# A change to a kernel

A Trainium2 kernel in raw Bass for eight cores. Each change is traced through the code before it is run; then its result is given, and at the end why.

## The kernel

This version passes the check below. Parts that the changes do not touch are left out, as marked.

~~~python
from contextlib import ExitStack
import numpy as np
import concourse.bass as bass
from concourse import mybir
FP32 = mybir.dt.float32
BF16 = mybir.dt.bfloat16
ALU = mybir.AluOpType
ACT = mybir.ActivationFunctionType
AX = mybir.AxisListType
P = 128
CORES = 8
BATCH, SEQ_LEN, DIM = 16, 256, 128
SEQS = BATCH // CORES
# ... lines 14 to 16 left out
WARM = {
    "moe_start": 10, "moe_gate": 4, "moe_scaled": 5, "lin_start": 15, "lin_layer": 9,
    "loc_begin": {8: 4, 12: 13, 13: 2, 16: 15, 17: 1}, "loc_normed1": 5, "tail_normed": 8, "tail_up": 3,
    "tail_out": 1, "ssm_out": 11, "ssm_end": 2, "ssm_first": {0: 5, 9: 4, 10: 1, 12: 13},
# ... lines 21 to 32 left out
    def sem(self, name):
        kind = name.split("_")[0]
        if kind not in self.sems:
            self.sems[kind], self.sem_stacks[kind] = {}, self.stack.enter_context(ExitStack())
        if name not in self.sems[kind]:
            self.sems[kind][name] = self.sem_stacks[kind].enter_context(self.nc.semaphore(name))
        return self.sems[kind][name]
# ... lines 40 to 61 left out
def place_packs(k, groups, mem=None):
    for g in groups:
        k.packs[g] = k.sbuf(f"pack_{g}", list(k.dram[f"pack_{g}"].shape), FP32, mem)
        at = 0
        for n in PACKS[g]:
            shape = k.shapes[n]
            size = int(np.prod(shape[1:]))
# ... lines 69 to 72 left out
            k.const[n] = view
            at += size
def place(k):
    nc = k.nc
    k.psum = k.stack.enter_context(nc.psum_tensor("psum", [P, 8, 512], FP32))
# ... lines 78 to 81 left out
    k.ssm_pick = k.sbuf("ssm_pick", [P, 2 * SSM_STATE, P], BF16)
# ... lines 83 to 87 left out
    k.const = {}
    k.packs = {}
    place_packs(k, ("first", "loc", "ssm"))
    k.ident, k.loc_wa, k.loc_wf = k.const["ident"], k.const["loc_wa"], k.const["loc_wf"]
# ... lines 92 to 108 left out
def prepare_tables(k, pool, piece, pieces):
    nc, T, layers = k.nc, SEQ_LEN // P, k.shapes["loc_wa"][1]
    if piece == 0:
        pool.wait_ge(k.pack_loaded["loc"], 16)
    if piece < layers:
        for tab, const, by in ((k.rot_cos, "loc_cos", "loc_scale"), (k.rot_sin, "loc_sin", "loc_scale_swapped")):
            nc.gpsimd.tensor_tensor(tab[:, T * piece:T * (piece + 1)], k.const[const],
                                    k.const[by][:, piece:piece + 1].broadcast_to([P, T, 2, HEAD_DIM]), ALU.mult)
    if piece == 1:
# ... lines 118 to 123 stand in the diff
        nc.gpsimd.tensor_copy(k.ssm_pick[:, rows, :], k.const["ssm_pick"][:, rows].unsqueeze(2).broadcast_to([P, size, P]))
def keep_warm(k, pe, out, times):
    for _ in range(times):
        k.nc.tensor.matmul(out[:, 0:P], k.ident[:], k.ident[:], start=True, stop=True)
# ... lines 128 to 143 left out
        last = k.nc.vector.bn_stats(b.stats[:, j, :], tile(j))
    last.then_inc(b.stats_done, 1)
def norm_mean(k, dve, b, t):
    settle(dve, b.stats_done, t + 1)
    for j in range(b.tiles):
        last = k.nc.vector.bn_aggr(b.mv[:, j, :], b.stats[:, j, :])
    last.then_inc(b.mean_done, 1)
    dve.wait_ge(b.mean_done, t + 1)
    k.nc.vector.tensor_scalar(b.var_eps[:], b.mv[:, :, 1], EPS, None, ALU.add).then_inc(b.var_ready, 1)
# ... lines 153 to 155 left out
def norm_apply(k, dve, b, t, out, tile, done):
    dve.wait_ge(b.rstd_ready, t + 1)
    for j in range(b.tiles):
        last = k.nc.vector.tensor_scalar(out(j), tile(j), b.mv[:, j, 0:1], b.rstd[:, j:j + 1],
                                         ALU.subtract, ALU.mult)
    last.then_inc(*done)
def moe_stage(k, name, opening=False, follow=None):
    nc, psum, x = k.nc, k.psum, k.x
    wg, wu, wd = k.const["moe_wg"], k.const["moe_wu"], k.const["moe_wd"]
    gate_w, sel, rank = k.const["moe_gate"], k.moe_sel, k.const["moe_rank"]
    GT = 2
    GROUPS = TILES // GT
    W = GT * P
    C = MOE_CHUNKS
    with ExitStack() as mem:
        def sb(n, shape, dtype=FP32):
            return k.sbuf(f"{name}_{n}", shape, dtype, mem)
# ... lines 173 to 177 left out
        hT = sb("hT", [P, 2, W])
# ... lines 179 to 195 left out
        hT_ready = k.sem("moe_hT_ready")
# ... lines 197 to 210 left out
        def bank(u): return psum[:, 3 + u, 0:W]
        def onehot_bank(u): return psum[0:EXPERTS, 3 + u, W:2 * W]
        def gate_ps(s): return psum[:, 5 + s, 0:W]
        def up_ps(s): return psum[:, 5 + s, W:2 * W]
        MASK = psum[:, 7, 0:W]
        def tiles(ap, t):
            return ap[:, bass.ts(t, GT), :]
        def transpose_h(pe, t, u):
            pe.wait_ge(h_ready, t + 1)
            for j in range(GT):
                last = nc.tensor.transpose(bank(u)[:, j * P:(j + 1) * P], h[:, u, j, :], k.ident[:])
            last.then_inc(hT_in_psum, 1)
        def gate(pe, t, u):
            pe.wait_ge(hT_ready, t + 1)
            for j in range(GT):
                last = nc.tensor.matmul(bank(u)[:, j * EXPERTS:(j + 1) * EXPERTS],
                                        hT[:, u, j * P:(j + 1) * P], gate_w[:], start=True, stop=True)
            last.then_inc(logits_ready, 1)
        def transpose_scaled(pe, t, u):
            pe.wait_ge(hs_ready, t + 1)
            for j in range(GT):
                nc.tensor.transpose(bank(u)[:, j * P:(j + 1) * P], hs[:, u, j, :], k.ident[:])
# ... lines 233 to 246 left out
        def down(pe, t, u, c):
            pe.wait_ge(hid_ready, C * t + c + 1)
            for j in range(GT):
                last = nc.tensor.matmul(bank(u)[:, j * P:(j + 1) * P], hid[:, c % 2, j * P:(j + 1) * P],
# ... lines 251 to 254 left out
        def row_statistics(dve, t, u):
# ... lines 256 to 263 left out
            nc.vector.tensor_scalar(var_eps[:, u, :], mv[:, u, :, 1], EPS, None, ALU.add).then_inc(var_ready, 1)
        def normalize(dve, t, u):
            dve.wait_ge(rstd_ready, t + 1)
            for j in range(GT):
                last = nc.vector.tensor_scalar(h[:, u, j, :], x[:, bass.ts(GT * t + j, 1), :], mv[:, u, j, 0:1],
                                               rstd[:, u, j:j + 1], ALU.subtract, ALU.mult)
            last.then_inc(h_ready, 1)
        def choose(dve, t, u):
            dve.wait_ge(logits_ready, t + 1)
            logits = bank(u)[:, 0:GT * EXPERTS].rearrange("p (j e) -> p j e", e=EXPERTS)
            nc.vector.tensor_reduce(top[:, u, :], logits, AX.X, ALU.max).then_inc(top_ready, 1)
            dve.wait_ge(top_ready, t + 1)
            nc.vector.tensor_tensor(is_top[:, u], logits,
                                    top[:, u, :].unsqueeze(2).broadcast_to([P, GT, EXPERTS]),
                                    ALU.is_equal).then_inc(front[u], 1)
            dve.wait_ge(front[u], 3)
            nc.vector.tensor_tensor(ranked[:, u], is_top[:, u], rank[:], ALU.mult).then_inc(front[u], 1)
# ... lines 281 to 283 left out
            nc.vector.tensor_tensor(onehot[:, u], ranked[:, u],
                                    first[:, u, :].unsqueeze(2).broadcast_to([P, GT, EXPERTS]), ALU.is_equal)
            dve.wait_ge(tanh_ready, t + 1)
            nc.vector.tensor_scalar(rw[:, u, :], tanh[:, u, :], 0.5, 0.5, ALU.mult, ALU.add).then_inc(front[u], 1)
            dve.wait_ge(front[u], 6)
            for j in range(GT):
                last = nc.vector.tensor_scalar(hs[:, u, j, :], h[:, u, j, :], rw[:, u, j:j + 1], None, ALU.mult)
            last.then_inc(hs_ready, 1)
        def hidden(dve, t, u, c):
            s = c % 2
            dve.wait_ge(silu_ready, C * t + c + 1)
            nc.vector.tensor_tensor(su[:, s, :], silu[:, s, :], up_ps(s), ALU.mult).then_inc(su_ready, 1)
            dve.wait_ge(su_ready, C * t + c + 1)
            dve.wait_ge(mask_in_psum, C * t + c + 1)
            nc.vector.tensor_tensor(hid[:, s, :], su[:, s, :], MASK, ALU.mult).then_inc(hid_ready, 1)
        def add_result(dve, t, u):
            dve.wait_ge(out_ready, t + 1)
            nc.vector.scalar_tensor_tensor(tiles(x, t), bank(u).rearrange("p (j f) -> p j f", f=DIM), 0.5,
                                           tiles(x, t), ALU.mult, ALU.add).then_inc(x_done, 1)
        def copy_hT(act, t, u):
            act.wait_ge(hT_in_psum, t + 1)
            nc.scalar.activation(hT[:, u, :], bank(u), ACT.Copy).then_inc(hT_ready, 1)
# ... lines 306 to 308 left out
        def copy_hsT(act, t, u):
            act.wait_ge(hsT_in_psum, t + 1)
            nc.scalar.activation(hsT[:, u, :], bank(u), ACT.Copy)
            nc.scalar.activation(maskT[:, u, :], onehot_bank(u), ACT.Copy).then_inc(hsT_ready, 1)
        def silu_gate(act, t, c):
            act.wait_ge(up_done, C * t + c + 1)
            nc.scalar.activation(silu[:, c % 2, :], gate_ps(c % 2), ACT.Silu).then_inc(silu_ready, 1)
# ... lines 316 to 328 left out
        with nc.Block() as block:
# ... lines 330 to 359 left out
            def _(dve):
# ... lines 361 to 364 left out
                if opening:
                    dve.wait_ge(k.pack_loaded["first"], 16)
                    nc.vector.tensor_copy(k.moe_sel[:], k.const["moe_sel"]).then_inc(k.sel_ready, 1)
# ... lines 368 to 409 left out
def linear_attention_stage(k, name="lin"):
    nc, psum, x, y = k.nc, k.psum, k.x, k.y
    T = SEQ_LEN // P
    gamma, beta, bias = k.const["lin_gamma"], k.const["lin_beta"], k.const["lin_bias"]
    LAYERS = k.shapes["lin_w"][1]
    with ExitStack() as mem:
        def sb(n, shape):
            return k.sbuf(f"{name}_{n}", shape, FP32, mem)
        h = sb("h", [P, SEQS, T, DIM])
        hT = sb("hT", [P, SEQS, SEQ_LEN])
# ... lines 420 to 430 left out
        def sem(n):
            return k.sem(f"{name}_{n}")
        y_ready, h_ready, bias_added = sem("y_ready"), sem("h_ready"), sem("bias_added")
        hT_in_psum, hT_ready = sem("hT_in_psum"), sem("hT_ready")
# ... lines 435 to 442 left out
        def W_k(l): return k.const["lin_w"][:, l, DIM:2 * DIM]
        def W_v(l): return k.const["lin_w"][:, l, 2 * DIM:3 * DIM]
        def W_out(l): return k.const["lin_w"][:, l, 3 * DIM:4 * DIM]
        def part(s, bank, at, n): return psum[:, 4 * s + bank, at:at + n]
# ... lines 447 to 464 left out
        def project_q(pe, l, s):
            pe.wait_ge(hT_ready, unit(l, s) + 1)
            nc.tensor.matmul(q_ps(s), W_q(l), hT[:, s, :], start=True, stop=True).then_inc(q_in_psum, 1)
        def project_k(pe, l, s):
            for j in range(T):
                last = nc.tensor.matmul(k_ps(s)[:, tile(j)], hT[:, s, tile(j)], W_k(l), start=True, stop=True)
            last.then_inc(k_in_psum, 1)
        def project_v(pe, l, s):
            nc.tensor.matmul(v_ps(s), W_v(l), hT[:, s, :], start=True, stop=True).then_inc(v_in_psum, 1)
# ... lines 474 to 512 left out
        def scale_q(dve, l, s):
            dve.wait_ge(expq_in_psum, unit(l, s) + 1)
            dve.wait_ge(inv_k_ready, unit(l, s) + 1)
            for j in range(T):
                last = nc.vector.tensor_scalar(expq[:, s, j, :], expq_ps(s)[:, tile(j)], inv_k[:, s, j:j + 1], None, ALU.mult)
            last.then_inc(expq_ready, 1)
        def scale_M(dve, l, s):
            dve.wait_ge(MT_in_psum, unit(l, s) + 1)
            dve.wait_ge(inv_q_ready, unit(l, s) + 1)
            nc.vector.tensor_scalar(MT[:, s, :], MT_ps(s), inv_q[:, s, :], None, ALU.mult).then_inc(MT_ready, 1)
        def add_out(dve, l, s):
# ... lines 524 to 526 left out
            nc.vector.tensor_tensor(rows, out_ps(s).rearrange("p (j f) -> p j f", f=DIM), rows, ALU.add).then_inc(y_ready, 1)
        def copy_hT(act, l, s):
            act.wait_ge(hT_in_psum, unit(l, s) + 1)
            nc.scalar.activation(hT[:, s, :], hT_ps(s), ACT.Identity, bias=beta[:, l:l + 1], scale=gamma[:, l:l + 1])\
              .then_inc(hT_ready, 1)
        def exp_q(act, l, s):
            act.wait_ge(max_q_ready, unit(l, s) + 1)
            nc.scalar.activation(expq_T[:, s, :], q_ps(s), ACT.Exp, bias=neg_max_q[:, s, :], accum_out=sum_q[:, s, :])\
              .then_inc(exp_q_ready, 1)
        def exp_k(act, l, s):
            act.wait_ge(max_k_ready, unit(l, s) + 1)
            for j in range(T):
                last = nc.scalar.activation(expk[:, s, j, :], k_ps(s)[:, tile(j)], ACT.Exp, bias=neg_max_k[:, s, j:j + 1],
                                            accum_out=sum_k[:, s, j:j + 1])
            last.then_inc(exp_k_ready, 1)
        def copy_vT(act, l, s):
            act.wait_ge(v_in_psum, unit(l, s) + 1)
            nc.scalar.activation(vT[:, s, :], v_ps(s), ACT.Copy).then_inc(vT_ready, 1)
        def copy_G(act, l, s):
            act.wait_ge(G_in_psum, unit(l, s) + 1)
            nc.scalar.activation(G[:, s, :], G_ps(s), ACT.Copy).then_inc(G_ready, 1)
        def add_bias(pool, l, s):
            settle(pool, h_ready, unit(l, s) + 1)
            rows = y[:, rows_of(s), :]
            nc.gpsimd.tensor_tensor(rows, rows, bias[:, l:l + 1, :].broadcast_to([P, T, DIM]), ALU.add).then_inc(bias_added, 1)
        with nc.Block() as block:
            @block.tensor
            def _(pe):
                keep_warm(k, pe, hT_ps(0), WARM["lin_start"])
                for l in range(LAYERS):
                    keep_warm(k, pe, hT_ps(0), WARM["lin_layer"])
# ... lines 558 to 574 left out
            def _(dve):
# ... lines 576 to 605 left out
                for s in range(SEQS):
                    dve.wait_ge(y_ready, unit(LAYERS, s) + 1)
                    nc.vector.tensor_tensor(x[:, rows_of(s), :], x[:, rows_of(s), :], y[:, rows_of(s), :], ALU.add)
# ... lines 609 to 631 left out
SSM_INNER, SSM_STATE, SSM_RANK, SSM_TAPS = 256, 16, 16, 4
def state_space(k, name, mem):
    nc, psum, x = k.nc, k.psum, k.x
    GT = SEQ_LEN // P
    GROUPS = TILES // GT
    W = GT * P
    GS = W // SEQ_LEN
    C = SSM_INNER // P
    N = SSM_STATE
    PAD = SSM_TAPS - 1
    DEPTH = 4
# ... lines 643 to 657 stand in the diff
    high = sb("high", [P, W], BF16)
    rest = sb("rest", [P, W])
    dt_low = sb("dt_low", [SSM_RANK, W])
# ... lines 661 to 667 left out
    starts_zero = k.sem(f"{name}_starts_zero")
    padding_zero = k.sem(f"{name}_padding_zero")
    h_ready = k.sem(f"{name}_h_ready")
# ... lines 671 to 679 stand in the diff
    bc_ready = k.sem(f"{name}_bc_ready")
    low_ready = k.sem(f"{name}_low_ready")
    dt_in_psum = k.sem(f"{name}_dt_in_psum")
# ... lines 683 to 693 left out
    y_added = k.sem(f"{name}_y_added")
    y_left = k.sem(f"{name}_y_left")
    gated_ready = k.sem(f"{name}_gated_ready")
# ... lines 697 to 702 stand in the diff
    WARM_BANK = psum[:, 3, :]
    LEFT_AT = 8
    def drive_of(t, n):
        return DRIVE_BANK if t + 1 < GROUPS or n < LEFT_AT else drive[:, n % 2]
    def y_bank(c): return psum[:, 7, c * W:(c + 1) * W]
    def out_bank(t): return FA if t + 1 < GROUPS else b_bank(0)
    def ahead(t, u, nxt, m):
        return (t, u, m) if m < N else (nxt, 1 - u, m - N)
    def pe_front(pe, n, t, u):
        if n == 3:
            pe.wait_ge(h_ready, t + 1)
            for j in range(GT):
                last = nc.tensor.transpose(FB[:, j * P:(j + 1) * P], h[:, j, :], k.ident[:])
            last.then_inc(hT_in_psum, 1)
# ... lines 717 to 731 stand in the diff
        if n == 10:
            pe.wait_ge(bc_ready, t + 1)
            pe.wait_ge(low_ready, t + 1)
            for c, bank in enumerate((FA, FB)):
                last = nc.tensor.matmul(bank, w_dt[:, c * P:(c + 1) * P], dt_low[:], start=True, stop=True)
# ... lines 737 to 741 left out
    def pe_rows_ahead(pe, t, u, nxt, n):
        g, v, m = ahead(t, u, nxt, n + 2)
# ... lines 744 to 748 left out
        g, v, m = ahead(t, u, nxt, n + 1)
# ... lines 750 to 769 left out
        b_rows(0, 0)
        b_rows(0, 1)
        c_rows(0, 0)
    def pe_work(pe, t, u, nxt, prev, follow):
        for n in range(N):
            if nxt is not None:
                keep_warm(k, pe, WARM_BANK, WARM["ssm_first"].get(n, 0))
            pe_rows_ahead(pe, t, u, nxt, n)
            if n >= LAG:
                accumulate(pe, t, n - LAG, prev)
            elif prev is not None:
                accumulate(pe, prev, N + n - LAG, None)
            if n == OUT_AT and prev is not None:
                pe_out(pe, prev)
            if nxt is not None:
                pe_front(pe, n, nxt, 1 - u)
# ... lines 786 to 789 left out
    def dve_front(dve, n, t, u):
        def tile(j): return x[:, bass.ts(GT * t + j, 1), :]
        if n == 2:
            norm_statistics(k, dve, norm, t, tile)
# ... lines 794 to 812 stand in the diff
            dve.wait_ge(split_steps, 3 * t + 1)
            nc.vector.tensor_tensor(rest[64:P, :], FA[64:P, :], high[64:P, :], ALU.subtract).then_inc(split_steps, 1)
            dve.wait_ge(split_steps, 3 * t + 2)
# ... lines 816 to 819 left out
        if n == 13:
            dve.wait_ge(soft_ready, t + 1)
            nc.vector.tensor_tensor(dt[:, u], soft[:], soft_pos[:], ALU.add).then_inc(dt_ready, 1)
            dve.wait_ge(dt_ready, t + 1)
            nc.vector.tensor_tensor(dtu[:, u], dt[:, u], u_act[:, u], ALU.mult).then_inc(dtu_ready, 1)
    def dve_gate(dve, t, u):
        dve.wait_ge(y_added, DEPTH + N * (t + 1))
        for c in range(C):
            last = nc.vector.scalar_tensor_tensor(gated[:, c, :], u_act[:, u, c, :], skip[:, c:c + 1],
                                                  y_bank(c), ALU.mult, ALU.add)
        last.then_inc(y_left, 1)
    def pool_gate(pool, t, u):
        settle(pool, y_left, t + 1)
        nc.gpsimd.tensor_tensor(gated[:], gated[:], z_act[:, u], ALU.mult).then_inc(gated_ready, 1)
    def dve_out(dve, t):
        dve.wait_ge(out_in_psum, t + 1)
        group = x[:, bass.ts(t, GT), :]
        nc.vector.tensor_tensor(group, out_bank(t).rearrange("p (j f) -> p j f", f=DIM), group, ALU.add).then_inc(x_done, 1)
    def dve_drive(dve, t, u, n):
# ... lines 839 to 843 left out
        nc.vector.tensor_tensor(drive_of(t, n), dtu[:, u],
                                psum[:, 4 + n % 2:5 + n % 2, 0:W].broadcast_to([P, C, W]), ALU.mult).then_inc(drive_ready, 1)
    def dve_scan(dve, t, n):
# ... lines 847 to 850 left out
        nc.vector.tensor_tensor_scan(state[:, n % DEPTH].rearrange("p c w -> p (c w)"),
                                     decay[:, n % DEPTH].rearrange("p s l -> p (s l)"),
                                     drive_of(t, n).rearrange("p c w -> p (c w)"), 0.0, ALU.mult, ALU.add)\
          .then_inc(state_ready, 1)
    def dve_work(dve, t, u, nxt, prev, follow):
        for n in range(N):
            dve_scan(dve, t, n)
            g, v, m = ahead(t, u, nxt, n + 1)
# ... lines 859 to 865 left out
            if nxt is not None:
                dve_front(dve, n, nxt, 1 - u)
            else:
                if n == OUT_AT + 2:
                    settle(dve, x_done, 1)
                follow.dve(dve, n)
# ... lines 872 to 891 stand in the diff
            nc.scalar.activation(bc[0:64, u, :], FA[0:64, :], ACT.Copy).then_inc(low_ready, 1)
        if n == 12:
            act.wait_ge(dt_in_psum, t + 1)
            for c, bank in enumerate((FA, FB)):
                nc.scalar.activation(soft_pos[:, c, :], bank, ACT.Relu, bias=b_dt[:, c:c + 1])
                last = nc.scalar.activation(soft[:, c, :], bank, ACT.Abs, bias=b_dt[:, c:c + 1])
# ... lines 898 to 901 left out
            nc.scalar.activation(soft[:], soft[:], ACT.Ln, bias=1.0).then_inc(soft_ready, 1)
    def act_decay(act, t, u, n):
# ... lines 904 to 906 left out
        for c in range(C):
            last = nc.scalar.activation(decay[:, n % DEPTH, GS * c:GS * (c + 1), 1:SEQ_LEN],
# ... lines 909 to 911 left out
    def act_work(act, t, u, nxt, prev, follow):
        for n in range(N):
            act.wait_ge(c_in_psum, N * t + n + 1)
            act.wait_ge(read_ready, N * t + n + 1)
            nc.scalar.activation(c_row[:, n % DEPTH, :], C_BANK, ACT.Copy).then_inc(c_ready, 1)
            g, v, m = ahead(t, u, nxt, n + 1)
            if g is not None:
                act_decay(act, g, v, m)
            if nxt is not None:
                act_front(act, n, nxt, 1 - u)
# ... lines 922 to 926 left out
    def pool_work(pool, t, u, nxt, prev, follow):
        for n in range(N):
# ... lines 929 to 932 left out
            nc.gpsimd.tensor_tensor(read[:, s], state[:, s],
                                    c_row[:, s:s + 1, :].broadcast_to([P, C, W]), ALU.mult).then_inc(read_ready, 1)
            if n == GATE_AT and prev is not None:
                pool_gate(pool, prev, 1 - u)
            if nxt is not None:
                pool_front(pool, n, nxt, 1 - u)
            else:
                follow.pool(pool, n)
# ... lines 941 to 947 stand in the diff
        for t in range(GROUPS):
            yield t, t % 2, t + 1 if t + 1 < GROUPS else None, t - 1 if t > 0 else None
    def main(follow):
        nonlocal decay, drive, state, c_row, read, gated
        with ExitStack() as work:
            def sb(n, shape):
                return k.sbuf(f"{name}_{n}", shape, FP32, work)
            decay = sb("decay", [P, DEPTH, C * GS, SEQ_LEN])
# ... lines 956 to 960 left out
            with nc.Block() as block:
                @block.tensor
                def _(pe):
# ... lines 964 to 970 left out
                    keep_warm(k, pe, C_BANK, WARM["ssm_out"])
                    pe_out(pe, GROUPS - 1)
                    keep_warm(k, pe, C_BANK, WARM["ssm_end"])
# ... lines 974 to 1012 left out
def local_attention(k, name, mem):
    nc, psum, x, y = k.nc, k.psum, k.x, k.y
    T = SEQ_LEN // P
# ... lines 1016 to 1020 left out
    C = HID_CHUNKS
    mask, ident_bf = k.loc_mask, k.loc_ident
    shift, carry = k.const["loc_shift"], k.const["loc_carry"]
    ln_g, ln_b, b1, b2 = (k.const[f"loc_{n}"] for n in ("lng", "lnb", "b1", "b2"))
# ... lines 1025 to 1029 left out
    def sb(n, shape, dtype=FP32):
        return k.sbuf(f"{name}_{n}", shape, dtype, mem)
    hT = sb("hT", [P, SEQS, SEQ_LEN])
# ... lines 1033 to 1042 left out
    def sem(n):
        return k.sem(f"loc_{n}")
    edge_zero, x_done = sem("edge_zero"), sem("x_done")
    y_for_attn, y_for_ffn = sem("y_for_attn"), sem("y_for_ffn")
    hT_in_psum, hT_ready = sem("hT_in_psum"), sem("hT_ready")
# ... lines 1048 to 1063 left out
    HT = psum[:, 3, 0:SEQ_LEN]
    def qk_bank(j, b): return psum[:, 2 * j + b, :]
    def v_bank(j): return psum[:, j, :]
    def qkT_bank(j, b): return psum[:, (2 + b, b)[j], :]
    def score_bank(a): return psum[:, 4 + a, :]
    def o_bank(half): return psum[:, 4 + 2 * half, :]
    ATTN = psum[:, 5, 0:SEQ_LEN]
    def f_half(s, bank, half): return psum[:, 4 * s + bank, half * SEQ_LEN:(half + 1) * SEQ_LEN]
# ... lines 1072 to 1086 left out
    def project(pe, l, s, j, b):
        pe.wait_ge(hT_ready, 2 * (unit(l, s) + 1))
        nc.tensor.matmul(qk_bank(j, b), hT[:, s, j * P:(j + 1) * P], w_qkv(l)[:, b * INNER:(b + 1) * INNER],
                         start=True, stop=True).then_inc(qk_in_psum[b], 1)
    def project_v(pe, l, s, j):
        pe.wait_ge((by_sin_ready[0], square_ready[1])[j], T * unit(l, s) + 1)
        nc.tensor.matmul(v_bank(j), hT[:, s, j * P:(j + 1) * P], w_qkv(l)[:, QK:QK + INNER], start=True, stop=True)\
# ... lines 1094 to 1105 left out
    def scores(pe, l, s, half):
# ... lines 1107 to 1119 left out
        W = WINDOW
# ... lines 1121 to 1208 left out
    def unit_norm(dve, l, s, j, b):
# ... lines 1210 to 1213 left out
        nc.vector.scalar_tensor_tensor(half, inv_norm[:, s, j, of(b)].unsqueeze(2).broadcast_to([P, HEADS, HEAD_DIM]),
                                       INV_NORM_MAX, half, ALU.min, ALU.mult).then_inc(rot_ready[b], 1)
# ... lines 1216 to 1221 left out
    def divide(dve, l, s, a):
# ... lines 1223 to 1226 left out
        nc.vector.tensor_tensor(by_row(prob[:, a]), by_row(prob[:, a]),
                                inv_total[:, a, :].unsqueeze(2).broadcast_to([P, STEPS, P]),
                                ALU.mult).then_inc(prob_ready, 1)
    def add_attention(dve, l, s):
        dve.wait_ge(attn_in_psum, unit(l, s) + 1)
        rows = y[:, rows_of(s), :]
        nc.vector.tensor_tensor(rows, ATTN.rearrange("p (j f) -> p j f", f=DIM), rows, ALU.add).then_inc(y_for_ffn, 1)
    def ffn_statistics(dve, l, s):
# ... lines 1235 to 1245 left out
        nc.vector.tensor_scalar(f_var[:, s, :], f_mv[:, s, :, 1], EPS, None, ALU.add).then_inc(f_var_ready, 1)
# ... lines 1247 to 1253 left out
    def ffn_affine(dve, l, s):
        dve.wait_ge(fhT_in_psum, unit(l, s) + 1)
        nc.vector.tensor_scalar(fhT[:, s, :], f_half(s, 1, 0), ln_g[:, l:l + 1], ln_b[:, l:l + 1],
                                ALU.mult, ALU.add).then_inc(fhT_ready, 1)
    def hidden(dve, l, s, c):
        dve.wait_ge(gelu_ready, C * unit(l, s) + c + 1)
        nc.vector.scalar_tensor_tensor(hid[:, s, c, :], a_ps(s, c), b1[:, 2 * C * l + c:2 * C * l + c + 1],
                                       gelu[:, s, c, :], ALU.add, ALU.mult).then_inc(hid_ready, 1)
    def add_ffn(dve, l, s):
# ... lines 1263 to 1265 left out
        nc.vector.tensor_tensor(rows, f_half(s, 0, 1).rearrange("p (j f) -> p j f", f=DIM), rows,
                                ALU.add).then_inc(y_for_attn, 1)
    def shifted_copy(dst, src, done):
        H = DIM // 2
        nc.scalar.activation(dst[0:H, :], src[0:H, :], ACT.Copy).then_inc(done, 1)
        nc.scalar.activation(dst[H:DIM, 1:SEQ_LEN], src[H:DIM, 0:SEQ_LEN - 1], ACT.Copy).then_inc(done, 1)
    def copy_hT(act, l, s):
        act.wait_ge(hT_in_psum, unit(l, s) + 1)
        shifted_copy(hT[:, s, :], HT, hT_ready)
# ... lines 1275 to 1278 left out
    def copy_v(act, l, s, j):
        act.wait_ge(v_in_psum, T * unit(l, s) + j + 1)
        half = slice(WINDOW, P) if j == 0 else slice(0, WINDOW)
        nc.scalar.activation(v_mid[half, s, :], v_bank(j)[half, :], ACT.Copy)
        nc.scalar.activation(v[:, s, j, :], v_bank(j), ACT.Copy).then_inc(v_ready, 1)
    def copy_qkT(act, l, s, j, b):
        act.wait_ge(qkT_in_psum[b], T * unit(l, s) + j + 1)
        nc.scalar.activation((qT, kT)[b][:, s, :, j * P:(j + 1) * P],
                             qkT_bank(j, b).rearrange("p (c n) -> p c n", n=P), ACT.Copy).then_inc(qkT_ready[b], 1)
    def exponential(act, l, s, a):
        act.wait_ge(top_ready, STEPS * unit(l, s) + a + 1)
        for g in range(STEPS):
            cols = slice(g * P, (g + 1) * P)
            last = nc.scalar.activation(prob[:, a, cols], score_bank(a)[:, cols], ACT.Exp,
                                        bias=neg_top[:, a, g:g + 1], accum_out=total[:, a, g:g + 1])
        last.then_inc(exp_ready, 1)
    def copy_prob_T(act, l, s, a):
        act.wait_ge(prob_T_in_psum, STEPS * unit(l, s) + a + 1)
        nc.scalar.activation(prob_T[:, a, :], score_bank(a), ACT.Copy).then_inc(prob_T_ready, 1)
    def copy_oT(act, l, s, half):
        act.wait_ge(oT_in_psum, 2 * unit(l, s) + half + 1)
        after(act, attn_in_psum, unit(l, s))
        nc.scalar.activation(oT[:, HALF * half:HALF * (half + 1), :],
                             o_bank(half).rearrange("p (c n) -> p c n", n=SEQ_LEN), ACT.Copy).then_inc(oT_ready, 1)
    def gate(act, l, s, c):
        act.wait_ge(up_done, C * unit(l, s) + c + 1)
        i = 2 * C * l + C + c
        nc.scalar.activation(gelu[:, s, c, :], g_ps(s, c), ACT.Gelu, bias=b1[:, i:i + 1]).then_inc(gelu_ready, 1)
    def add_sin(pool, l, s, j, b):
# ... lines 1308 to 1310 left out
        nc.gpsimd.tensor_tensor(qk[:, j, half], qk[:, j, half], by_sin[:, j, half], ALU.add)\
# ... lines 1312 to 1319 left out
    def add_bias(pool, l, s):
        settle(pool, fh_ready, unit(l, s) + 1)
        rows = y[:, rows_of(s), :]
        nc.gpsimd.tensor_tensor(rows, rows, b2[:, l:l + 1, :].broadcast_to([P, T, DIM]), ALU.add).then_inc(bias_added, 1)
# ... lines 1324 to 1329 left out
    def finish(dve, s):
        dve.wait_ge(y_for_attn, SEQS * LAYERS + s + 1)
        nc.vector.scalar_tensor_tensor(x[:, rows_of(s), :], y[:, rows_of(s), :], 0.5, x[:, rows_of(s), :],
                                       ALU.mult, ALU.add).then_inc(x_done, 1)
# ... lines 1334 to 1345 left out
    def begin_dve(dve, n):
        if n == 6:
            nc.vector.memset(hT[DIM // 2:DIM, :, 0:1], 0.0).then_inc(edge_zero, 1)
# ... lines 1349 to 1390 left out
    def run(follow):
        nonlocal neg_top, total, inv_total, prob, prob_T, oT, f_stats, f_mv, f_var, f_rstd, fh, fhT, gelu, hid
        with ExitStack() as work:
            def sb(n, shape):
                return k.sbuf(f"{name}{1 if follow else 2}_{n}", shape, FP32, work)
# ... lines 1396 to 1409 left out
            with nc.Block() as block:
                @block.tensor
                def _(pe):
                    for l in range(LAYERS):
# ... lines 1414 to 1457 left out
                            follow.pe(pe, 4)
                        attention_out(pe, l, 1)
                        if more:
                            project(pe, l + 1, 0, 0, QUERIES)
                        if not more:
                            keep_warm(k, pe, psum[:, 3, :], WARM["tail_out"])
                        shift_rows(pe, l, 1)
                        if not more and follow:
                            follow.pe(pe, 6)
                        if more:
                            project(pe, l + 1, 0, 1, QUERIES)
                            project(pe, l + 1, 0, 1, KEYS)
                        if not more:
                            keep_warm(k, pe, psum[:, 3, :], WARM["tail_normed"])
                        transpose_normed(pe, l, 1)
                        if more:
                            project_v(pe, l + 1, 0, 1)
                            keep_warm(k, pe, psum[:, 7, :], WARM["loc_normed1"])
                        if not more and follow:
                            follow.pe(pe, 9)
                        if more:
                            project_v(pe, l + 1, 0, 0)
                        if not more:
                            keep_warm(k, pe, psum[:, 3, :], WARM["tail_up"])
                        up(pe, l, 1, 0)
                        up(pe, l, 1, 1)
                        if more:
                            transpose_qk(pe, l + 1, 0, 0, KEYS)
                            transpose_qk(pe, l + 1, 0, 1, KEYS)
# ... lines 1487 to 1496 left out
                def _(dve):
# ... lines 1498 to 1501 left out
                    for l in range(LAYERS):
# ... lines 1503 to 1540 left out
                            rotate(dve, l + 1, 0, 0, KEYS)
                        if not more:
                            finish(dve, 0)
# ... lines 1544 to 1553 stand in the diff
                        ffn_statistics(dve, l, 1)
                        if more:
                            head_squares(dve, l + 1, 0, 0, QUERIES)
# ... lines 1557 to 1582 left out
                def _(act):
                    if follow:
                        follow.prepare_act(act)
                    for l in range(LAYERS):
# ... lines 1587 to 1628 left out
                            square_qk(act, l + 1, 0, 1, QUERIES)
                        if not more and follow:
                            follow.act(act, 5)
# ... lines 1632 to 1639 stand in the diff
                            copy_qkT(act, l + 1, 0, 0, KEYS)
                        gate(act, l, 1, 1)
                        if not more and follow:
# ... lines 1643 to 1690 left out
def build(nc, dram, shapes):
    with ExitStack() as stack:
# ... lines 1693 to 1702 left out
        ssm = state_space(k, "ssm", stack)
        local.run(follow=ssm)
        k.clear("loc")
        ssm.run(follow=local)
        local.run(follow=None)
        store_stage(k)
def shape_constants():
    c = {"ident": np.eye(P, dtype=np.float32)}
    expert_of = 2 * np.arange(MOE_CHUNKS)[:, None] + np.arange(P)[None, :] // EXPERT_HID
    c["moe_sel"] = (np.arange(EXPERTS)[:, None, None] == expert_of[None]).astype(np.float32)
    c["moe_rank"] = np.broadcast_to(EXPERTS - np.arange(EXPERTS, dtype=np.float32), (P, 2, EXPERTS))
    pick = np.tile(np.eye(2 * SSM_STATE, dtype=np.float32), (P // (2 * SSM_STATE), 1))
    pick[0:2 * SSM_STATE] = 0
    c["ssm_pick"] = pick
    f = np.float32
    half = np.arange(0, HEAD_DIM, 2, dtype=f)
    inv_freq = f(1.0) / f(10000.0) ** (half / f(HEAD_DIM))
    pos = np.arange(SEQ_LEN, dtype=f)
# ... lines 1721 to 1723 left out
    both = np.stack([8 * stretch, 1 / stretch], axis=1)
    cos, sin = np.cos(angle)[:, None] * both, np.sin(angle)[:, None] * both
    def by_tile(v):
        return v.reshape(SEQ_LEN // P, P, 2, HEAD_DIM).swapaxes(0, 1).astype(f)
    c["loc_cos"] = by_tile(np.concatenate([cos, cos], axis=-1))
    c["loc_sin"] = by_tile(np.concatenate([-sin, sin], axis=-1))
    i, j = np.arange(WINDOW)[:, None], np.arange(WINDOW)[None, :]
    own, before, never = j <= i, j >= i, np.zeros((WINDOW, WINDOW), bool)
    rows = [np.concatenate([own, never], 1), np.concatenate([before, own], 1),
            np.concatenate([own, before], 1), np.concatenate([before, own], 1)]
    pairs = np.concatenate([np.concatenate(rows[0:2]), np.concatenate(rows[2:4])], axis=1)
    c["loc_mask"] = np.where(np.tile(pairs, (1, 2)), 0, MASKED).astype(np.float32)
    c["loc_shift"] = np.eye(P, k=1, dtype=np.float32)
    c["loc_carry"] = np.eye(P, k=-(P - 1), dtype=np.float32)
    return c
def layouts(i):
# ... lines 1740 to 1745 left out
    a["lin_w"] = np.concatenate([qkv, i["L0_attn_w_out"]], axis=2).swapaxes(0, 1)
    a["lin_gamma"] = i["L0_attn_gamma"].T
    a["lin_beta"] = i["L0_attn_beta"].T
    a["lin_bias"] = np.broadcast_to(i["L0_attn_b_out"], (P,) + i["L0_attn_b_out"].shape)
    chunks = SSM_INNER // P
    def by_chunk(v):
        return v.reshape((chunks, P) + v.shape[1:]).swapaxes(0, 1)
    a["ssm_win"] = i["L1_attn_W_in"]
    wx = i["L1_attn_W_xproj"]
    low, rows = wx[:, :SSM_RANK], wx[:, SSM_RANK:]
# ... lines 1756 to 1762 stand in the diff
    a["ssm_alog"] = by_chunk(i["L1_attn_A_log"])
    layers = i["L1_ffn_wo"].shape[0]
    w_o = i["L1_ffn_wo"].reshape(layers, INNER // P, P, DIM).transpose(0, 2, 1, 3).reshape(layers, P, -1)
    a["loc_wa"] = np.concatenate([i["L1_ffn_wqkv"], w_o], axis=2).swapaxes(0, 1)
    hid = i["L1_ffn_w2"].shape[1]
    def pad(v, axis):
        width = [(0, 0)] * v.ndim
        width[axis] = (0, HID_CHUNKS * P - hid)
        return np.pad(v, width)
    w1, b1 = i["L1_ffn_w1"], i["L1_ffn_b1"]
    w2 = pad(i["L1_ffn_w2"], 1).reshape(layers, HID_CHUNKS, P, DIM).transpose(0, 2, 1, 3).reshape(layers, P, -1)
    a["loc_wf"] = np.concatenate([pad(w1[..., :hid], 2), pad(w1[..., hid:], 2), w2], axis=2).swapaxes(0, 1)
    b1 = np.stack([pad(b1[:, :hid], 1), pad(b1[:, hid:], 1)], axis=1)
    a["loc_b1"] = b1.reshape(layers * 2 * HID_CHUNKS, P).T
    a["loc_b2"] = np.broadcast_to(i["L1_ffn_b2"], (P,) + i["L1_ffn_b2"].shape)
    a["loc_lng"] = i["L1_ffn_ln_g"].T
    a["loc_lnb"] = i["L1_ffn_ln_b"].T
    scale = np.stack([i["L1_ffn_q_scale"], i["L1_ffn_k_scale"]], axis=1)
    a["loc_scale"] = np.broadcast_to(scale, (P,) + scale.shape)
    a["loc_scale_swapped"] = np.broadcast_to(np.roll(scale, HEAD_DIM // 2, axis=-1), (P,) + scale.shape)
    return a
PACKS = {
    "first": ("ident", "moe_gate", "moe_rank", "moe_sel"),
    "moe": ("moe_wg", "moe_wu", "moe_wd"),
# ... lines 1787 to 1793 stand in the diff
    rows = [a.reshape(a.shape[0], -1) for a in (arrays[n] for n in names)]
    return np.concatenate([np.pad(r, ((0, P - r.shape[0]), (0, 0))) for r in rows], axis=1)
def by_core(x):
# ... lines 1797 to 1802 left out
def kernel(**inputs):
    import concourse.bacc as _bacc
    from concourse.bass_utils import run_bass_kernel_spmd as _run
    inputs = {n: np.asarray(v) for n, v in inputs.items()}
    arrays = layouts(inputs) | shape_constants()
    shared = {f"pack_{g}": np.ascontiguousarray(pack(arrays, names)) for g, names in PACKS.items()}
    shapes = {n: a.shape for n, a in arrays.items()}
    x = by_core(inputs["L0_attn_x"])
    per_core = [{"x": np.ascontiguousarray(x[c])} | shared for c in range(CORES)]
# ... lines 1812 to 1814 left out
    out = np.stack([r["out"] for r in results])
    return out.transpose(0, 2, 1, 3).reshape(BATCH, SEQ_LEN, DIM)
~~~

## The check

Each version is built for the chip and then run in the instruction-level simulator with its race detector on. The run must end, and the outputs must be finite and agree with the reference within bounds. A version can fail by a data race, a semaphore race, a deadlock, NaN or inf, wrong values, a read of memory that it has not written, or a refusal by the build. The simulator fills memory that was never written with NaN and refuses most reads of bytes that still belong to an earlier tile.

## Change 1, to the kernel above

~~~diff
--- before.py
+++ after.py
@@ -118,6 +118,9 @@
         nc.gpsimd.tensor_copy(k.loc_mask[:], k.const["loc_mask"])
         nc.gpsimd.tensor_copy(k.loc_ident[:], k.ident)
         pool.wait_ge(k.pack_loaded["ssm"], 16)
+        nc.gpsimd.tensor_tensor(k.const["ssm_wtap"][:], k.const["ssm_wtap"][:],
+                                k.const["ssm_win"][:, 0:SSM_INNER].unsqueeze(1).broadcast_to([P, SSM_TAPS, SSM_INNER]),
+                                ALU.mult)
     if piece >= layers:
         size = 2 * SSM_STATE // (pieces - layers)
         rows = slice((piece - layers) * size, (piece - layers + 1) * size)
@@ -643,15 +646,13 @@
     GATE_AT, OUT_AT = 3, 4
     LAG = 2
     w_in, w_x, w_dt, w_out = k.const["ssm_win"], k.const["ssm_wx"], k.const["ssm_wdt"], k.const["ssm_wout"]
-    taps, conv_b, b_dt, skip = k.const["ssm_taps"], k.const["ssm_convb"], k.const["ssm_bdt"], k.const["ssm_d"]
+    w_tap, conv_b, b_dt, skip = k.const["ssm_wtap"], k.const["ssm_convb"], k.const["ssm_bdt"], k.const["ssm_d"]
     a_log, pick = k.const["ssm_alog"], k.ssm_pick
     def sb(n, shape, dtype=FP32):
         return k.sbuf(f"{name}_{n}", shape, dtype, mem)
     A = sb("A", [P, C, N])
     h = sb("h", [P, GT, P])
-    hT = sb("hT", [P, W])
-    padded = sb("padded", [P, C, GS, PAD + SEQ_LEN])
-    conv = sb("conv", [P, C, GS, SEQ_LEN])
+    hT = sb("hT", [P, PAD + W])
     u_act = sb("u_act", [P, 2, C, W])
     z_act = sb("z_act", [P, 2, C, W])
     bc = sb("bc", [P, 2, W], BF16)
@@ -671,9 +672,7 @@
     hT_in_psum = k.sem(f"{name}_hT_in_psum")
     hT_ready = k.sem(f"{name}_hT_ready")
     xin_in_psum = k.sem(f"{name}_xin_in_psum")
-    xin_ready = k.sem(f"{name}_xin_ready")
     z_in_psum = k.sem(f"{name}_z_in_psum")
-    conv_steps = k.sem(f"{name}_conv_steps")
     u_ready = k.sem(f"{name}_u_ready")
     xdbl_in_psum = k.sem(f"{name}_xdbl_in_psum")
     split_steps = k.sem(f"{name}_split_steps")
@@ -697,6 +696,7 @@
     out_in_psum = k.sem(f"{name}_out_in_psum")
     x_done = k.sem(f"{name}_x_done")
     FA, FB = psum[:, 0, 0:W], psum[:, 1, 0:W]
+    Z_BANKS = psum[:, 0:C, W:2 * W]
     def b_bank(n): return psum[:, 4 + n % 2, 0:W]
     C_BANK = psum[:, 6, 0:W]
     DRIVE_BANK = psum[:, 2, 0:C * W].rearrange("p (c w) -> p c w", c=C)
@@ -717,15 +717,16 @@
         if n == 4:
             pe.wait_ge(hT_ready, t + 1)
             for c, bank in enumerate((FA, FB)):
-                last = nc.tensor.matmul(bank, w_in[:, c * P:(c + 1) * P], hT[:], start=True, stop=True)
-            last.then_inc(xin_in_psum, 1)
+                for tap in range(SSM_TAPS):
+                    nc.tensor.matmul(bank, w_tap[:, tap, c * P:(c + 1) * P], hT[:, tap:tap + W],
+                                     start=(tap == 0), stop=(tap == SSM_TAPS - 1)).then_inc(xin_in_psum, 1)
         if n == 6:
-            pe.wait_ge(xin_ready, t + 1)
-            for c, bank in enumerate((FA, FB)):
-                last = nc.tensor.matmul(bank, w_in[:, (C + c) * P:(C + c + 1) * P], hT[:], start=True, stop=True)
+            for c in range(C):
+                last = nc.tensor.matmul(Z_BANKS[:, c, :], w_in[:, (C + c) * P:(C + c + 1) * P], hT[:, PAD:PAD + W],
+                                        start=True, stop=True)
             last.then_inc(z_in_psum, 1)
         if n == 9:
-            pe.wait_ge(u_ready, t + 1)
+            pe.wait_ge(u_ready, C * (t + 1))
             for c in range(C):
                 last = nc.tensor.matmul(FA, w_x[:, c, :], u_act[:, u, c, :], start=(c == 0), stop=(c == C - 1))
             last.then_inc(xdbl_in_psum, 1)
@@ -794,19 +795,6 @@
             norm_mean(k, dve, norm, t)
         if n == 3:
             norm_apply(k, dve, norm, t, lambda j: h[:, j:j + 1, :], tile, (h_ready, 1))
-        if 5 <= n < 5 + SSM_TAPS:
-            tap = n - 5
-            if tap == 0:
-                dve.wait_ge(xin_ready, t + 1)
-            for c in range(C):
-                src = padded[:, c, :, tap:tap + SEQ_LEN]
-                if tap == 0:
-                    nc.vector.tensor_scalar(conv[:, c], src, taps[:, c, 0:1], conv_b[:, c:c + 1],
-                                            ALU.mult, ALU.add).then_inc(conv_steps, 1)
-                else:
-                    dve.wait_ge(conv_steps, C * SSM_TAPS * t + C * (tap - 1) + c + 1)
-                    nc.vector.scalar_tensor_tensor(conv[:, c], src, taps[:, c, tap:tap + 1], conv[:, c],
-                                                   ALU.mult, ALU.add).then_inc(conv_steps, 1)
         if n == 10:
             dve.wait_ge(xdbl_in_psum, t + 1)
             nc.vector.tensor_copy(high[64:P, :], FA[64:P, :]).then_inc(split_steps, 1)
@@ -872,20 +860,14 @@
     def act_front(act, n, t, u):
         if n == 4:
             act.wait_ge(hT_in_psum, t + 1)
-            nc.scalar.activation(hT[:], FB, ACT.Copy).then_inc(hT_ready, 1)
+            act.wait_ge(padding_zero, 1)
+            nc.scalar.activation(hT[:, PAD:PAD + W], FB, ACT.Copy).then_inc(hT_ready, 1)
         if n == 5:
-            act.wait_ge(padding_zero, 1)
-            act.wait_ge(xin_in_psum, t + 1)
             for c, bank in enumerate((FA, FB)):
-                last = nc.scalar.activation(padded[:, c, :, PAD:PAD + SEQ_LEN],
-                                            bank.rearrange("p (q l) -> p q l", l=SEQ_LEN), ACT.Copy)
-            last.then_inc(xin_ready, 1)
-        if n == 9:
+                act.wait_ge(xin_in_psum, C * SSM_TAPS * t + SSM_TAPS * (c + 1))
+                nc.scalar.activation(u_act[:, u, c, :], bank, ACT.Silu, bias=conv_b[:, c:c + 1]).then_inc(u_ready, 1)
             act.wait_ge(z_in_psum, t + 1)
-            for c, bank in enumerate((FA, FB)):
-                nc.scalar.activation(z_act[:, u, c, :], bank, ACT.Silu)
-            act.wait_ge(conv_steps, C * SSM_TAPS * (t + 1))
-            nc.scalar.activation(u_act[:, u], conv[:].rearrange("p c q l -> p c (q l)"), ACT.Silu).then_inc(u_ready, 1)
+            nc.scalar.activation(z_act[:, u], Z_BANKS, ACT.Silu)
         if n == 10:
             act.wait_ge(xdbl_in_psum, t + 1)
             nc.scalar.activation(dt_low[:], FA[0:SSM_RANK, :], ACT.Copy)
@@ -941,7 +923,7 @@
     def prepare_act(act):
         nc.scalar.activation(A[:], a_log, ACT.Exp).then_inc(A_exp_ready, 1)
     def prepare_dve(dve):
-        nc.vector.memset(padded[:], 0.0).then_inc(padding_zero, 1)
+        nc.vector.memset(hT[:, 0:PAD], 0.0).then_inc(padding_zero, 1)
         dve.wait_ge(A_exp_ready, 1)
         nc.vector.tensor_scalar(A[:], A[:], -1.0, None, ALU.mult).then_inc(A_ready, 1)
     def groups():
@@ -1544,10 +1526,6 @@
                         if not more and follow:
                             follow.dve(dve, 2)
                             follow.dve(dve, 3)
-                            follow.dve(dve, 5)
-                            follow.dve(dve, 6)
-                            follow.dve(dve, 7)
-                            follow.dve(dve, 8)
                         add_attention(dve, l, 1)
                         if more:
                             head_squares(dve, l + 1, 0, 0, KEYS)
@@ -1632,8 +1610,6 @@
                         if more:
                             square_qk(act, l + 1, 0, 1, KEYS)
                             copy_v(act, l + 1, 0, 1)
-                        if not more and follow:
-                            follow.act(act, 9)
                         gate(act, l, 1, 0)
                         if more:
                             copy_v(act, l + 1, 0, 0)
@@ -1756,7 +1732,7 @@
     a["ssm_wx"] = by_chunk(np.concatenate([low, np.zeros_like(low), rows, rows, rows], axis=1))
     a["ssm_wdt"] = i["L1_attn_W_dt"]
     a["ssm_wout"] = by_chunk(i["L1_attn_W_out"])
-    a["ssm_taps"] = by_chunk(i["L1_attn_conv_k"][:, 0, :].T)
+    a["ssm_wtap"] = np.broadcast_to(i["L1_attn_conv_k"][:, 0, :], (P, SSM_TAPS, SSM_INNER))
     a["ssm_convb"] = by_chunk(i["L1_attn_conv_b"])
     a["ssm_bdt"] = by_chunk(i["L1_attn_b_dt"])
     a["ssm_d"] = by_chunk(i["L1_attn_D"])
@@ -1787,7 +1763,7 @@
     "lin": ("lin_w", "lin_gamma", "lin_beta", "lin_bias"),
     "loc": ("loc_cos", "loc_sin", "loc_scale", "loc_scale_swapped", "loc_mask", "loc_shift", "loc_carry",
             "loc_b1", "loc_b2", "loc_lng", "loc_lnb", "loc_wa", "loc_wf"),
-    "ssm": ("ssm_pick", "ssm_win", "ssm_wx", "ssm_wdt", "ssm_wout", "ssm_taps", "ssm_convb", "ssm_bdt", "ssm_d",
+    "ssm": ("ssm_pick", "ssm_win", "ssm_wx", "ssm_wdt", "ssm_wout", "ssm_wtap", "ssm_convb", "ssm_bdt", "ssm_d",
             "ssm_alog"),
 }
 def pack(arrays, names):
~~~

### Trace

**Step 1. The hunks in order.**
- `prepare_tables`, piece 1: Pool multiplies `ssm_wtap` in place by `ssm_win[:, 0:256]`.
- `state_space` locals: `taps` becomes `w_tap`. `padded` and `conv` go, and `hT` becomes [128, 259].
- Semaphores `xin_ready` and `conv_steps` go.
- `Z_BANKS = psum[:, 0:2, 256:512]` is new.
- `pe_front`: n=4 makes eight matmuls with eight increments. n=6 loses its wait and writes `Z_BANKS`. n=9 waits `u_ready` at 2(t+1).
- `dve_front`: the tap steps at n=5..8 go.
- `act_front`: n=4 writes `hT[:, 3:259]`. n=5 does both u Silus, then waits `z_in_psum` and does the z Silu. n=9 goes.
- `prepare_dve`: the memset moves to `hT[:, 0:3]`.
- Local tail: `follow.dve` 5..8 and `follow.act(act, 9)` go.
- `layouts` and `PACKS`: `ssm_taps` becomes `ssm_wtap`, shape (128, 4, 256).

**Step 2. Sizes.** SEQS = 2 and SEQ_LEN = 256. TILES is not printed, but two sequences of two tiles give 4, so GROUPS = 2, W = 256, GS = 1, C = 2. Per partition, `ssm_wtap` has 4096 bytes against 32 for `taps`. `hT` grows by 12, `padded` frees 2·259·4 = 2072 and `conv` frees 2048. The net is 4096 − 32 + 12 − 2072 − 2048 = −44 bytes, though the pack and the work buffers may have different lifetimes. Space does not look threatened.

**Step 3. Is the folded convolution the same function?** The old result was conv[l] = Σ taps[tap]·padded[l+tap] + b, where padded holds three zeros and then W_inᵀh. The new one is Σ (W_in·k[tap])ᵀ hT[l+tap]. `w_tap[d, tap, c]` = conv_k[tap, 0, c]·W_in[d, c], matching `by_chunk(conv_k[:, 0, :].T)`. A group is one sequence because GS = 1, so three zero columns suffice. `hT[:, 3:259]` is 256 columns, which also matches the z operand. The bias goes into Silu through `conv_b[:, c:c+1]`. Values agree.

**Step 4. The Pool product.** `ssm_wtap` and `ssm_win` lie in the ssm pack, and `pool.wait_ge(k.pack_loaded["ssm"], 16)` precedes. The output is [P, 4, 256], the second input broadcasts over taps, and all are FP32 in SBUF. Each Q7 core works on its own partitions, so the in-place form reads only its own bytes. The call sites and the block edge before the first PE use are not printed; that ordering cannot be closed here.

**Step 5. Accumulation bits.** In bank 0 the PE writes FA taps 0..3 with `start` only at tap 0, then bank 1 likewise. `Z_BANKS[:, 0]` with `start=True` clears bank 0's bits after FA's fourth matmul. MATMULs complete in program order, and nothing adds to FA afterwards, so data survive.

`xin_in_psum` counts: t=0 gives FA 4, FB 8; t=1 gives 12 and 16. ACT waits 8t+4(c+1) = 4, 8, 12, 16. These match. `u_ready` rises by 2 per group; the PE waits 2 and then 4. Match.

**Step 6. Is `hT` free for group 1?** ACT writes it at n=4, t=1. The readers for t=0 are the tap and z matmuls. ACT waited `z_in_psum` ≥ 1 in its own queue, and z is last in PE order. The zero columns are written once, and `padding_zero` orders them ahead of ACT's `hT_ready`, on which the PE waits. Closed.

**Step 7. Does removing `pe.wait_ge(xin_ready, t + 1)` leave a bank conflict?** ACT's first u Silu reads bank 0 columns 0:256 once `xin_in_psum` reaches 4. The PE's n=6 matmul writes bank 0 columns 256:512 in the same quadrants, and the n=6 branch has no wait. The Trainium skill's PSUM page says such a pair collides even at disjoint columns. For group 0 this happens in `local.run(follow=ssm)`: `follow.pe(pe, 4)`, `attention_out`, `shift_rows`, `follow.pe(pe, 6)`. The waits in `shift_rows` are left out, so whether they cover ACT's read is not shown. This is a possible fault, dependent on timing or hidden waits.

**Step 8. The new z wait in group 0.** ACT's `follow.act(act, 5)` waits `z_in_psum` ≥ 1. The PE reaches `follow.pe(pe, 6)` before `transpose_normed` and `up(pe, l, 1, 0)`. `gate(act, l, 1, 0)` comes after ACT's call and the matching `up` after the PE's. `follow.pe(pe, 9)` needs `u_ready` = 2, which ACT gives before its z wait. From the printed part there is no cycle, provided that what `shift_rows` needs from ACT precedes the call.

**Step 9. The new z wait in group 1, inside `ssm.run`.** With t=0 and nxt=1, ACT's loop per n is:
- wait `c_in_psum` ≥ n+1, wait `read_ready`, copy `C_BANK` and increment `c_ready`;
- `act_decay` for n+1;
- `act_front(act, n, 1, 1)`.

The PE's loop per n is `pe_rows_ahead(n)`, `accumulate(n-2)`, then `pe_front(n)`. `pe_rows_ahead(n)` makes the C row for `ahead(..., n + 1)`.

First trip: row 0 is in `C_BANK`; at n=0 the PE makes row 1 once copy 0 has left. At n=4 the PE transposes nothing but waits `hT_ready` ≥ 2, given by ACT at n=4, and runs the taps. At n=5 the PE makes row 6 after copy 5, which ACT issues before `act_front(5)`. That proceeds.

ACT at n=5 copies row 5, does decay 6, waits `xin_in_psum` 12 and 16 (met), does both Silus, then `act.wait_ge(z_in_psum, t + 1)` with t=1, so ≥ 2. The value is 1. The second increment stands in `pe_front` at n=6.

**Step 10. Can the PE reach `pe_front(6)`?** Before it stands `pe_rows_ahead(6)`, which writes C row 7. `C_BANK = psum[:, 6, 0:W]` is one buffer and holds row 6. Row 6 is read by ACT's copy at n=6, behind the blocked wait at n=5 in the same in-order queue. The guard lies in left-out lines 750 on; but a single bank read once per n requires row 7 to wait for copy 6, meaning `c_ready` ≥ 7. `c_ready` stands at 6. The PE therefore waits for ACT at n=6, and ACT at n=5 waits for the PE's n=6. The loop closes. If no such guard existed, row 7 would overwrite an unread row 6, which a passing kernel cannot do.

Previously the z wait stood at n=9, three trips behind the PE's z, so the same handshake went through.

**Step 11. Remaining places.** `z_act[:, u]` is [P, 2, 256], and `Z_BANKS` has the same shape, a legal ScalarE read over two banks. Its reader, `pool_gate`, waits `y_left`, far downstream. The removed DVE taps leave no waiter on `conv_steps`, and no printed `xin_ready` wait of this stage remains.

**Step 12. Weighing.** The circle of steps 9 and 10 is met on every schedule once `ssm.run` reaches n=5 of its first group. The bank 0 overlap of step 7 would come earlier but depends on hidden waits and timing. The forecast is a deadlock between ACT at `z_in_psum` ≥ 2 and the PE at C row 7, with a PSUM bank conflict as second candidate.

Verdict before the run: it deadlocks (chance of passing: 4 in 100).

### Result

The version failed with a data race.

~~~text
PsumBankConflict: PSUM bank conflict (core 0): PE WRITE(psum) and the earlier Activation READ(psum) both use PSUM bank 0, partitions 0-31, and nothing orders them: the earlier instruction is Activation instruction #260 and engine PE is only synchronized with Activation instructions through #259.
Prior Instruction I-3008 : ACT Activation wait:S[ssm_xin_in_psum]>=4 out=[dt.float32@ssm_u_act_sb_set:[[1024, 128], [1, 256]]] in=[dt.float32@psum_set:[[4096, 128], [1, 256]], dt.float32@pack_ssm_sb_set+2336:[[2374, 128], [1, 1]], 1, 0] func=ActivationFunctionType.Silu  update:S[ssm_u_ready]++1
Current Instruction I-2365 :  PE Matmult out=[dt.float32@psum_set+256:[[4096, 128], [1, 256]]] in=[dt.float32@ssm_hT_sb_set+3:[[259, 128], [1, 256]], dt.float32@pack_ssm_sb_set+288:[[2374, 128], [1, 128]]] start_tensor_calc=True stop_tensor_calc=True tile_size=(128, 128) tile_position=(0, 0) 
~~~

## Trying a fix

Step 7 found it: Activation instruction #260 is the first u Silu, after `ssm_xin_in_psum` >= 4. The PE's z matmul at `psum_set+256` shares bank 0 and knows Activation only through #259. The repair must order both bank handovers without the circle of steps 9 and 10.

~~~diff
--- before.py
+++ after.py
@@ -675,4 +675,5 @@
     z_in_psum = k.sem(f"{name}_z_in_psum")
     u_ready = k.sem(f"{name}_u_ready")
+    z_left = k.sem(f"{name}_z_left")
     xdbl_in_psum = k.sem(f"{name}_xdbl_in_psum")
     split_steps = k.sem(f"{name}_split_steps")
@@ -722,4 +723,5 @@
                                      start=(tap == 0), stop=(tap == SSM_TAPS - 1)).then_inc(xin_in_psum, 1)
         if n == 6:
+            pe.wait_ge(u_ready, C * (t + 1))
             for c in range(C):
                 last = nc.tensor.matmul(Z_BANKS[:, c, :], w_in[:, (C + c) * P:(C + c + 1) * P], hT[:, PAD:PAD + W],
@@ -727,5 +729,5 @@
             last.then_inc(z_in_psum, 1)
         if n == 9:
-            pe.wait_ge(u_ready, C * (t + 1))
+            pe.wait_ge(z_left, t + 1)
             for c in range(C):
                 last = nc.tensor.matmul(FA, w_x[:, c, :], u_act[:, u, c, :], start=(c == 0), stop=(c == C - 1))
@@ -867,6 +869,7 @@
                 act.wait_ge(xin_in_psum, C * SSM_TAPS * t + SSM_TAPS * (c + 1))
                 nc.scalar.activation(u_act[:, u, c, :], bank, ACT.Silu, bias=conv_b[:, c:c + 1]).then_inc(u_ready, 1)
+        if n == 9:
             act.wait_ge(z_in_psum, t + 1)
-            nc.scalar.activation(z_act[:, u], Z_BANKS, ACT.Silu)
+            nc.scalar.activation(z_act[:, u], Z_BANKS, ACT.Silu).then_inc(z_left, 1)
         if n == 10:
             act.wait_ge(xdbl_in_psum, t + 1)
@@ -1611,4 +1614,6 @@
                             square_qk(act, l + 1, 0, 1, KEYS)
                             copy_v(act, l + 1, 0, 1)
+                        if not more and follow:
+                            follow.act(act, 9)
                         gate(act, l, 1, 0)
                         if more:
~~~

The PE's z matmuls now follow both u Silus, counts 2 and 4, and its n=9 write of `FA` follows the z Silu, counts 1 and 2. ACT waits for z at n=9, so its copies 6 to 9 no longer stand behind that wait. Both handshakes use the trips of the passing kernel. One semaphore comes after two went. Left-out waits that relied on the removed DVE taps remain the risk. Chance of passing: 87 in 100.

The patched version passed the check.

The pass confirms that `u_ready` at n == 6 closes the reported pair and that both handshakes end; the patched version was not run on a chip. The patch cures the fault. It gives up the change's early z Silu, which returns with `follow.act(act, 9)` to n == 9, and makes the first z matmul wait for both u Silus. No run tested the `z_left` hunk alone, and none reached the deadlock of step 10.

## Why change 1 failed

The Trainium skill's PSUM page gives the deciding rule: two engines may not touch one bank × quadrant together, even at disjoint columns. Before the change, ACT copied both banks to `padded`, and `pe.wait_ge(xin_ready, t + 1)` held the z matmuls until then.

A chip is exposed too: if the accesses overlap, the page gives `PSUM_COLLISION`, status 1004 and mostly wrong data for the reader.

The trace in hindsight. Step 7 found the exact pair, then left it as "a possible fault, dependent on timing or hidden waits". Step 12 ranked it below the deadlock, calling that "met on every schedule". Printed code spoke against the ranking: `local.run(follow=ssm)` precedes `ssm.run`, so the group 0 pair comes first. The u Silus increment only `u_ready`, and the only printed PE wait on it stood at n == 9. The check reports missing order, so timing did not matter.

Steps 8 and 11 also missed a second pair. At n == 9 the PE writes FA in bank 0 behind `u_ready` alone, and ACT gives that count before its z Silu reads `Z_BANKS`, so no wait printed in that branch ordered the write after that read. The patched version puts `z_left` there.

Step 10 supplied a guard on `C_BANK` from lines left out and built a certainty on it, though the same uncertainty was used to demote step 7. The cycle was not met: the failing run stopped earlier. It remains likely in the failing version. The patched version avoids it, because at n == 9 ACT waits for a z that the PE issues at n == 6, behind row 7, which needs only copy 6.

To carry over. When a matmul output moves into the unused columns of a bank, or a PE wait before such a write is removed, look for a wait that orders the PE write after the other engine's last access to any column of that bank in the same quadrants. If the only printed signal of that access is awaited later, rank the conflict by program order ahead of faults in later phases.
